# A change to a kernel

A Trainium2 kernel in raw Bass. Each change is traced through the code before it is run; then its result is given, and at the end why.

## The inputs

From the reference program:

~~~python
kernel_name = 'mk_xattn_ffn_d1_seqx_r2_d8ec2c'
~~~

The reference program's inputs, by name, type and shape:

~~~text
x: float32 [8, 100, 512]
ctx_1024: float32 [8, 722, 512]
L0_xattn_in_proj_w: float32 [1536, 512]
L0_xattn_in_proj_b: float32 [1536]
L0_xattn_out_proj_w: float32 [512, 512]
L0_xattn_out_proj_b: float32 [512]
L0_xattn_wq: float32 [512, 512]
L0_xattn_bq: float32 [512]
L0_xattn_wk: float32 [512, 512]
L0_xattn_bk: float32 [512]
L0_xattn_wv: float32 [512, 512]
L0_xattn_bv: float32 [512]
L0_xattn_w1: float32 [2048, 512]
L0_xattn_b1: float32 [2048]
L0_xattn_w2: float32 [512, 2048]
L0_xattn_b2: float32 [512]
L0_xattn_g1: float32 [512]
L0_xattn_be1: float32 [512]
L0_xattn_g2: float32 [512]
L0_xattn_be2: float32 [512]
L0_xattn_g3: float32 [512]
L0_xattn_be3: float32 [512]
L0_ffn_Wg: float32 [512, 8]
L0_ffn_w1: float32 [512, 2048]
L0_ffn_w2: float32 [2048, 512]
~~~

## The kernel

This version passes the check below. Parts that the changes do not touch are left out, as marked.

~~~python
from contextlib import ExitStack
import concourse.bass as bass
from concourse import mybir
F32 = mybir.dt.float32
F32R = mybir.dt.float32r
ALU = mybir.AluOpType
ACT = mybir.ActivationFunctionType
AX = mybir.AxisListType
P = 128
B, T, D = 8, 100, 512
M = 722
FF = 2048
NE = 8
N = B * T
HALF = N // 2
HB = B // 2
KC = D // P
# ... lines 18 to 26 left out
SCALE = 1.0 / float(D) ** 0.5
WARM_UP = 11
U_Q, U_K, U_VO, S_CQ, S_CK, U_A, U_CV = range(7)
# ... lines 30 to 50 left out
POS = {nh: i for i, nh in enumerate(ORDER)}
# ... lines 52 to 58 left out
assert all(POS[n, 0] > at for at, n in SPLIT_AT.items() if n in LAST)
# ... lines 60 to 75 left out
def build(nc, x, ctxt, ctxn, wvo, wts, consts, g3, be3, out):
    with ExitStack() as ctx:
        def sem(name):
            return ctx.enter_context(nc.semaphore(name))
        base = 16512
        at = {}
        for name, size in (("X", 2 * KC * N * 4), ("R1", 2 * KC * N * 4), ("R2", 29696), ("R3", B * D * 4),
                           ("R4", 2 * KC * 724 * 4), ("R5", 2 * MC * D * 4), ("R6", KC * M * 4 + MC * D * 4),
                           ("W", 5 * KC * D * 4), ("C", 2976)):
            at[name] = base
            base += (size + 31) // 32 * 32
        def sb(name, region, offset, shape, dt=F32):
            return nc.alloc_sbuf_tensor_at(name, shape, dt, offset=at[region] + offset)
        HS = KC * HALF * 4
        def halves(name, region, dt=F32R, start=0, step=2 * HS):
            return [sb(name + str(h), region, start + step * h, [P, KC, HALF], dt) for h in range(2)]
        XH = halves("XH", "X")
        XL = halves("XL", "X", start=HS)
        XS = halves("XS", "X", F32)
        XT = halves("XT", "X", F32, HS)
        xn = [sb("xn%d" % h, "X", 2 * HS * h, [T, HB, D]) for h in range(2)]
        qT = halves("qT", "R1", F32)
        kT = halves("kT", "R1", F32, HS)
        AH = halves("AH", "R1")
        AL = halves("AL", "R1", start=HS)
        AT = halves("AT", "R1", F32, HS)
        QH = halves("QH", "R2")
        QL = halves("QL", "R2", start=HS)
        acc = halves("acc", "R2", F32, step=HS)
        tok = sb("tok", "R3", 0, [T, B, D])
        CTS = KC * 724 * 4
        ctH = [sb("ctH0", "R4", 0, [P, KC, 724], F32R), sb("ctH1", "R2", 0, [P, KC, 724], F32R)]
        ctL = [sb("ctL0", "R4", CTS, [P, KC, 724], F32R), sb("ctL1", "R3", 0, [P, KC, 724], F32R)]
        cnH = sb("cnH", "R5", 0, [P, MC, D], F32R)
        cnL = sb("cnL", "R5", MC * D * 4, [P, MC, D], F32R)
        prob = [sb("prob0", "R2", 4 * HS, [T, MC * P]), sb("prob1", "R2", 2 * HS, [T, MC * P])]
# ... lines 112 to 118 stand in the diff
        g3b = sb("g3b", "R5", 0, [P, D])
        be3b = sb("be3b", "R5", 2048, [P, D])
        glog = sb("glog", "R5", 4096, [2 * NE, N])
        outb = sb("outb", "R5", 8192, [T, B, D])
        ctR = sb("ctR", "R6", 0, [P, KC, M])
        cnR = sb("cnR", "R6", KC * M * 4, [P, MC, D])
        wat = [("W", 0), ("W", 16384), ("R6", 0), ("R5", 8192)]
        WH = [sb("WH%d" % i, r, o, [P, KC, D], F32R) for i, (r, o) in enumerate(wat)]
        WL = [sb("WL%d" % i, r, o + 8192, [P, KC, D], F32R) for i, (r, o) in enumerate(wat)]
        WR = sb("WR", "W", 32768, [P, KC, D])
        VH, VL = [sb(name, "R4", o, [P, KC, D], F32R) for name, o in (("VH", 0), ("VL", 8192))]
        OH, OL = [sb(name, "R1", o, [P, KC, D], F32R) for name, o in (("OH", 0), ("OL", 8192))]
        VR, OR = [sb(name, "R2", o, [P, KC, D]) for name, o in (("VR", 0), ("OR", 8192))]
        off = [0]
        def small(name, shape, dt=F32):
            size = 4
            for s in shape[1:]:
                size *= s
            t = sb(name, "C", off[0], shape, dt)
            off[0] += (size + 31) // 32 * 32
            return t
        ident = small("ident", [P, P])
        cst = small("cst", [P, C_ALL])
# ... lines 142 to 156 stand in the diff
        veps = small("veps", [T, HB])
        rstd = small("rstd", [T, B])
        nmr = small("nmr", [T, B])
        nhalf = small("nhalf", [T, HB])
        smx = small("smx", [T, B])
        snb = small("snb", [T, B])
        ssum = small("ssum", [T, B])
        srec = small("srec", [T, B])
        cshift = small("cshift", [T, B])
        gl, gtop, gexp = [sb(name, "R5", o, [T, B, NE]) for name, o in (("gl", 7296), ("gtop", 7552), ("gexp", 7808))]
        gsm = small("gsm", [T, 8, B])
        assert off[0] <= 2976, off[0]
        ps = ctx.enter_context(nc.psum_tensor("ps", [P, 8, 512], F32))
# ... lines 170 to 202 left out
        stats_ready = sem("stats_ready")
        nmr_ready = sem("nmr_ready")
        tok_ready = sem("tok_ready")
        to_tok = sem("to_tok")
        to_feat = sem("to_feat")
        x_affine = sem("x_affine")
        x_high, x_ready = sem("x_high"), sem("x_ready")
        s_scores, s_max, s_exp, s_norm = sem("s_scores"), sem("s_max"), sem("s_exp"), sem("s_norm")
        s_probT, s_probT_sb = sem("s_probT"), sem("s_probT_sb")
        s_att, s_att_high, s_att_low = sem("s_att"), sem("s_att_high"), sem("s_att_low")
        qk_made = sem("qk_made")
        qk_high, qk_low = sem("qk_high"), sem("qk_low")
# ... lines 215 to 222 stand in the diff
        c_att_sb = sem("c_att_sb")
        c_attT, c_attT_high, c_attT_low = sem("c_attT"), sem("c_attT_high"), sem("c_attT_low")
        g_rows, g_rows_sb, g_cols, g_shift = sem("g_rows"), sem("g_rows_sb"), sem("g_cols"), sem("g_shift")
        g_exp, g_weight = sem("g_exp"), sem("g_weight")
        out_ready = sem("out_ready")
        def half(t, h, k):
            return t[h][:, k, :]
        def tokens(t, b):
            return t[b // HB][:, :, b % HB * T:(b % HB + 1) * T]
        def wait_w_low(eng, n, k):
            if n == U_VO:
                eng.wait_ge(vo_low, k + 1)
# ... lines 235 to 253 left out
        def raw(ap):
            return ap.bitcast(F32)
        operand = {}
        for n in range(NU):
            operand[n] = (XH, XL)
# ... lines 259 to 357 left out
                sp.dma_start(out[b], outb[:, b, :]).then_inc(stored, 16)
            last = (KC - 1) * P
            for i, (a, c) in enumerate(((0, last), (last, D))):
                for b in range(HB, B, 2):
                    sp.wait_ge(out_ready, HB * i + b + 2)
                    sp.dma_start(out[b:b + 2, :, a:c].rearrange("b t d -> t b d"),
                                 outb[:, b:b + 2, a:c]).then_inc(stored, 16)
            sp.wait_ge(stored, 16 * B)
        @block.gpsimd
        def _(pool):
            pool.memset(ident[:, :], 0.0).then_inc(pool_step, 1)
            pool.wait_ge(pool_step, 1)
# ... lines 370 to 378 stand in the diff
            pool.memset(cnR[:, MC - 1, :], 0.0).then_inc(pads_set, 1)
            def inverse_deviation(i, h):
                pool.wait_ge(stats_ready, i + 1)
                if i >= 1:
                    pool.wait_ge(rstd_ready, i)
                pool.tensor_scalar(veps[:, :], mv[:, HB * h:HB * (h + 1), 1], EPS, None,
                                   ALU.add).then_inc(pool_step, 1)
                pool.wait_ge(pool_step, i + 3)
                pool.tensor_tensor(rstd[:, HB * h:HB * (h + 1)], veps[:, :], nhalf[:, :],
                                   ALU.pow).then_inc(rstd_ready, 1)
            def split_weights(n, chunks=range(KC)):
                for k in chunks:
                    pool.wait_ge(w_high, KC * LOADED.index(n) + k + 1)
                    pool.tensor_tensor(WL[SLOT[n]][:, k, :], WR[:, k, :], raw(WH[SLOT[n]][:, k, :]),
                                       ALU.subtract).then_inc(w_low_pool, 1)
            def split_cn(b, i):
                pool.wait_ge(cn_high, 3 * b + i + 1)
                pool.tensor_tensor(cnL[:, 2 * i:2 * i + 2, :], cnR[:, 2 * i:2 * i + 2, :],
                                   raw(cnH[:, 2 * i:2 * i + 2, :]), ALU.subtract).then_inc(cn_low_pool, 1)
            def split_o(k):
                pool.wait_ge(o_high, k + 1)
                pool.tensor_tensor(OL[:, k, :], OR[:, k, :], raw(OH[:, k, :]), ALU.subtract).then_inc(o_low_pool, 1)
# ... lines 401 to 428 left out
            for b in range(B):
                pool.tensor_tensor(tok[:, b, :], tok[:, b, :], be3b[0:T, :], ALU.add).then_inc(xres_ready, 1)
# ... lines 431 to 438 left out
        def _(pe):
            def unit(n, h, groups=range(KC)):
                at = POS[n, h]
                mh, ml = operand[n]
                for e in groups:
                    pn, ph = ORDER[at - 1]
# ... lines 445 to 455 left out
                    elif at >= 1:
# ... lines 457 to 460 left out
                    dst = ps[:, bank(n, h, e), 0:HALF]
                    for k in range(KC):
                        if e == 0:
                            wait_operand(pe, n, h, k)
                        if e == 0 and h == 0:
                            wait_w_low(pe, n, k)
                        wh = WH[SLOT[n]][:, k, e * P:(e + 1) * P]
                        wl = WL[SLOT[n]][:, k, e * P:(e + 1) * P]
                        pe.matmul(dst, wh, half(mh, h, k), start=(k == 0), stop=False)
                        pe.matmul(dst, wh, half(ml, h, k), start=False, stop=False)
                        mm = pe.matmul(dst, wl, half(mh, h, k), start=False, stop=(k == KC - 1))
                    mm.then_inc(gemm_done, 1)
            def to_features(i, h, tiles):
                pe.wait_ge(tok_ready, 8 * i + HB * (h + 1))
                if i == 0 and h == 1:
                    pe.wait_ge(vo_low, KC)
                first = 0 if i == 0 and h == 0 else 4
                for k in range(KC):
                    for j in range(HB):
                        mm = pe.transpose(ps[:, first + k, j * T:(j + 1) * T], tiles[:, j, k * P:(k + 1) * P],
                                          ident[0:T, 0:T])
                    mm.then_inc(to_feat, 1)
            def to_tokens(i, h, n, src, chunks=range(KC)):
                for k in chunks:
                    pe.wait_ge(dve_evac, dve_count(n, h, k))
                    if (i, h, k) == (4, 1, KC - 1):
                        pe.wait_ge(out_ready, 2 * HB)
                    for j in range(HB):
                        if k:
                            pass
                        elif i == 2 and h == 0:
                            pe.wait_ge(*((c_exp, B) if j < 2 else (c_probT_low, B)))
                        elif i == 4 and h == 1:
# ... lines 494 to 498 left out
                        mm = pe.transpose(ps[0:T, 4 + j, k * P:(k + 1) * P], src[h][:, k, j * T:(j + 1) * T],
                                          ident[:, :])
                        if k == KC - 1 or (i, h, k) == (4, 1, KC - 2):
                            mm.then_inc(to_tok, 1)
            def self_scores(h):
                pe.wait_ge(act_evac, act_count(U_K, h, KC - 1))
                pe.wait_ge(x_ready, 2 * KC)
                for j in range(HB):
                    cols = slice(j * T, (j + 1) * T)
                    for k in range(KC):
                        mm = pe.matmul(ps[0:T, 4 + h, cols], qT[h][:, k, cols], kT[h][:, k, cols],
                                       start=(k == 0), stop=(k == KC - 1))
                mm.then_inc(s_scores, 1)
            def combine_weights(k):
# ... lines 513 to 517 left out
                for e in range(KC):
# ... lines 519 to 521 left out
                    mm = pe.matmul(dst, VL[:, k, cols], OH[:, k, :], start=False, stop=(k == KC - 1))
                    if k == KC - 1:
                        mm.then_inc(vo_made, 1)
            def combine_bias():
                pe.wait_ge(x_ready, 2 * KC)
                pe.wait_ge(u_o_ready, 1)
                for e in range(KC):
                    mm = pe.matmul(ps[:, 7, e:e + 1], u_o[:, e * P:(e + 1) * P], ones1[:, :], start=True, stop=True)
                mm.then_inc(vo_bias, 1)
            def combine_cross(k):
                wait_w_low(pe, S_CQ, k)
                wait_w_low(pe, S_CK, k)
                qh, ql = WH[SLOT[S_CQ]], WL[SLOT[S_CQ]]
                kh, kl = WH[SLOT[S_CK]], WL[SLOT[S_CK]]
                for e in range(KC):
                    if k == 0:
                        pe.wait_ge(dve_evac, dve_count(U_VO, 1, e))
                    dst, cols = ps[:, e, :], slice(e * P, (e + 1) * P)
                    pe.matmul(dst, qh[:, k, cols], kh[:, k, :], start=(k == 0), stop=False)
                    pe.matmul(dst, qh[:, k, cols], kl[:, k, :], start=False, stop=False)
                    mm = pe.matmul(dst, ql[:, k, cols], kh[:, k, :], start=False, stop=(k == KC - 1))
# ... lines 543 to 557 stand in the diff
                    pe.wait_ge(vob_ready, 1)
                for j in range(HB):
                    mm = pe.transpose(ps[0:T, 6 + h, j * T:(j + 1) * T], sprob[h][:, j, :], ident[0:T, 0:T])
                mm.then_inc(s_probT, 1)
            def self_attend(h):
                pe.wait_ge(s_probT_sb, h + 1)
                for k in range(KC):
                    if h == 0:
                        pe.wait_ge(act_evac, act_count(U_K, 1, k))
                    else:
                        pe.wait_ge(dve_evac, dve_count(U_VO, 0, k))
                    for j in range(HB):
# ... lines 570 to 587 stand in the diff
                if b % HB == 0:
                    pe.wait_ge(dve_evac, dve_count(U_A, b // HB, KC - 1))
                if b == 0:
                    pe.wait_ge(x_ready, 16)
                if b >= 1:
                    pe.wait_ge(c_exp, b)
                pe.wait_ge(pads_set, 3 if b == 0 else 5)
                qh, ql = tokens(AH, b), tokens(AL, b)
                for k in range(KC):
                    pe.wait_ge(ct_low, 2 * b + k // 2 + 1)
                    for i in range(2):
                        ch = ctH[b % 2][:, k, i * MH:i * MH + MW]
                        cl = ctL[b % 2][:, k, i * MH:i * MH + MW]
# ... lines 601 to 603 left out
                        mm = pe.matmul(dst, ql[:, k, :], ch, start=False, stop=(k == KC - 1))
                mm.then_inc(c_scores, 1)
            def cross_prob_transpose(b):
                pe.wait_ge(c_exp, b + 1)
                pe.wait_ge(pads_set, 6 if b == 0 else 7)
                if b == 0:
                    pe.wait_ge(c_col_sb, 1)
                if b >= 1:
                    pe.wait_ge(c_probT_low, b)
                for c in range(MC):
                    mm = pe.transpose(ps[:, 6 + c // 3, (c % 3) * T:(c % 3 + 1) * T],
                                      prob[b % 2][:, c * P:(c + 1) * P], ident[0:T, 0:T])
                mm.then_inc(c_probT, 1)
# ... lines 617 to 629 left out
            def cross_attend_transpose(b):
# ... lines 631 to 635 left out
                for k in range(KC):
                    mm = pe.transpose(ps[:, 3, k * T:(k + 1) * T], utok[:, b % 2, k * P:(k + 1) * P],
                                      ident[0:T, 0:T])
                mm.then_inc(c_attT, 1)
            def gate_rows(h):
                pe.wait_ge(x_ready, 32)
                for k in range(KC):
                    pe.matmul(ps[0:2 * NE, 4 + h, 0:HALF], wgS[:, k, :], half(XH, h, k), start=(k == 0), stop=False)
                    mm = pe.matmul(ps[0:2 * NE, 4 + h, 0:HALF], wgS[:, k, :], half(XL, h, k), start=False,
                                   stop=(k == KC - 1))
                mm.then_inc(g_rows, 1)
            def gate_columns():
                pe.wait_ge(g_rows_sb, 2)
                for b in range(B):
                    mm = pe.matmul(ps[0:T, 6, b * NE:(b + 1) * NE], glog[:, b * T:(b + 1) * T], fold[:, :],
                                   start=True, stop=True)
                mm.then_inc(g_cols, 1)
# ... lines 653 to 662 left out
            unit(U_Q, 0)
            to_features(0, 1, tiles[1])
            unit(U_K, 0)
            unit(U_Q, 1)
            self_scores(0)
            unit(U_K, 1)
            self_prob_transpose(0)
            combine_bias()
            self_scores(1)
            self_attend(0)
            unit(U_VO, 0, [0, 1, 2])
            self_prob_transpose(1)
            unit(U_VO, 0, [3])
# ... lines 676 to 683 stand in the diff
            combine_cross(1)
            combine_cross(2)
# ... lines 686 to 694 stand in the diff
            unit(U_A, 1, [2, 3])
            cross_prob_transpose(0)
            cross_scores(1)
            for b in range(B):
                cross_attend(b)
                if b + 1 < B:
                    cross_prob_transpose(b + 1)
                if b + 2 < B:
                    cross_scores(b + 2)
                else:
                    unit(U_CV, 0, [[0, 1], [2, 3]][b + 2 - B])
                cross_attend_transpose(b)
# ... lines 707 to 747 left out
        def _(act):
            def split_weights(n, k):
# ... lines 750 to 760 left out
                act.activation(WH[SLOT[n]][:, k, :], WR[:, k, :], ACT.Copy).then_inc(w_high, 1)
            def split_ct(b, i):
# ... lines 763 to 767 left out
                act.activation(ctH[b % 2][:, 2 * i:2 * i + 2, 0:M], ctR[:, 2 * i:2 * i + 2, :],
                               ACT.Copy).then_inc(ct_high, 1)
            def split_cn(b, i):
# ... lines 771 to 773 left out
                act.activation(cnH[:, 2 * i:2 * i + 2, :], cnR[:, 2 * i:2 * i + 2, :],
                               ACT.Copy).then_inc(cn_high, 1)
            def unit(n, h, groups=range(KC)):
                for e in groups:
                    src = ps[:, bank(n, h, e), 0:HALF]
# ... lines 779 to 781 left out
                    if kind == "fp32":
                        dst, col = (qT, C_BQ) if n == U_Q else (kT, C_BK)
                        act.activation(half(dst, h, e), src, ACT.Identity,
                                       bias=cst[:, col + e:col + e + 1]).then_inc(act_evac, 1)
                    elif kind == "split":
                        act.activation(half(AH, h, e), src, ACT.Identity, bias=gv[:, e:e + 1]).then_inc(act_evac, 1)
                    elif kind == "relu_bias":
                        col = C_B1 + KC * ((n - U_F) // 2) + e
                        act.activation(half(AT, h, e), src, ACT.Relu, bias=cst[:, col:col + 1])
                        act.activation(half(AH, h, e), src, ACT.Relu,
                                       bias=cst[:, col:col + 1]).then_inc(act_evac, 1)
                    elif kind == "relu":
                        act.activation(half(AH, h, e), src, ACT.Relu).then_inc(act_evac, 1)
# ... lines 795 to 797 left out
            def normalise(i, h, dst):
                act.wait_ge(nmr_ready, 2 * i + h + 1)
                for j in range(HB // 2, HB):
                    b = HB * h + j
                    src = tok[:, b, :] if i in (0, 3) else ps[0:T, 4 + j, :]
                    act.activation(dst[:, j, :], src, ACT.Identity, bias=nmr[:, b:b + 1],
                                   scale=rstd[:, b:b + 1]).then_inc(tok_ready, 1)
            def norm_features(i, h):
                for k in range(KC):
                    act.wait_ge(to_feat, 8 * i + KC * h + (KC if i == 2 else k + 1))
                    src = ps[:, k if (i, h) == (0, 0) else 4 + k, 0:HALF]
                    if i in (0, 3):
                        act.activation(half(XH, h, k), src, ACT.Copy).then_inc(x_high, 1)
                        continue
                    gc, bc = (C_G1, C_E1) if i == 1 else (C_G2, C_E2)
                    gain, shift = cst[:, gc + k:gc + k + 1], cst[:, bc + k:bc + k + 1]
                    if k % 2:
                        act.wait_ge(x_affine, 4 * (i - 1) + 2 * h + k // 2 + 1)
                        act.activation(half(XH, h, k), half(XT, h, k), ACT.Copy).then_inc(x_high, 1)
                        continue
                    act.activation(half(XT, h, k), src, ACT.Identity, bias=shift, scale=gain)
                    act.activation(half(XH, h, k), src, ACT.Identity, bias=shift,
                                   scale=gain).then_inc(x_high, 1)
            def self_exp(h):
                act.wait_ge(s_max, h + 1)
                for j in range(HB):
                    b = HB * h + j
                    ex = act.activation(sprob[h][:, j, :], ps[0:T, 4 + h, j * T:(j + 1) * T], ACT.Exp,
                                        bias=snb[:, b:b + 1], scale=SCALE, accum_out=ssum[:, b:b + 1])
                ex.then_inc(s_exp, 1)
            def self_probT(h):
                act.wait_ge(s_probT, h + 1)
                act.activation(sprobT[h][:, :, :].rearrange("p a b -> p (a b)"), ps[0:T, 6 + h, 0:HALF],
                               ACT.Copy).then_inc(s_probT_sb, 1)
            def self_attended(h):
# ... lines 833 to 842 stand in the diff
                    act.wait_ge(c_probT, b - 1)
                act.activation(prob[b % 2][:, 0:M].rearrange("p (i m) -> p i m", i=2), ps[0:T, 4:6, 0:MH],
                               ACT.Exp, bias=snb[:, b:b + 1], scale=SCALE,
                               accum_out=ssum[:, b:b + 1]).then_inc(c_exp, 1)
            def cross_probT(b):
                act.wait_ge(c_probT, b + 1)
                if b >= 2:
                    act.wait_ge(c_chunk, MC * (b - 1))
                act.activation(ptH[b % 2][:, :].rearrange("p (i m) -> p i m", i=2), ps[:, 6:8, 0:3 * T],
                               ACT.Copy).then_inc(c_probT_high, 1)
            def cross_attended(b):
                act.wait_ge(c_chunk, MC * (b + 1))
# ... lines 855 to 857 left out
                act.activation(utok[:, b % 2, :], ps[0:T, 2, :], ACT.Copy,
                               scale=srec[:, b:b + 1]).then_inc(c_att_sb, 1)
            def cross_attendedT(b):
                act.wait_ge(c_attT, b + 1)
                act.activation(tokens(AH, b), ps[:, 3, 0:KC * T].rearrange("p (k t) -> p k t", k=KC),
                               ACT.Copy).then_inc(c_attT_high, 1)
            tiles = [tok[:, 0:HB, :], tok[:, HB:B, :]]
            tiles2 = [tok2[:, 0:HB, :], tok2[:, HB:B, :]]
            def split_vo(k):
                act.wait_ge(vo_loaded[k], 32)
                act.activation(VH[:, k, :], VR[:, k, :], ACT.Copy).then_inc(v_high, 1)
                act.activation(OH[:, k, :], OR[:, k, :], ACT.Copy).then_inc(o_high, 1)
# ... lines 870 to 875 left out
            norm_features(0, 0)
            split_weights(U_Q, 2)
            split_weights(U_Q, 3)
            for e in range(KC):
                act.wait_ge(vo_made, e + 1)
                act.activation(WH[SLOT[U_VO]][:, e, :], ps[:, 4 + e, :], ACT.Copy).then_inc(vo_high, 1)
            act.wait_ge(consts_loaded, 16)
            act.activation(wgS[:, :, 0:NE], cst[:, C_WG:C_ALL].rearrange("p (k e) -> p k e", k=KC),
                           ACT.Copy).then_inc(small_high, 1)
            normalise(0, 1, tiles[1])
            unit(U_Q, 0)
            norm_features(0, 1)
            unit(U_K, 0)
            split_ct(0, 0)
            unit(U_Q, 1)
            self_exp(0)
            split_ct(0, 1)
            unit(U_K, 1)
            self_probT(0)
            self_exp(1)
            self_attended(0)
            unit(U_VO, 0, [0, 1, 2])
            self_probT(1)
            unit(U_VO, 0, [3])
# ... lines 900 to 907 stand in the diff
            split_cn(0, 2)
            act.wait_ge(qk_made, KC)
# ... lines 910 to 920 stand in the diff
            cross_exp(0)
            unit(U_A, 1, [2, 3])
            cross_probT(0)
            split_ct(2, 0)
            cross_exp(1)
            split_ct(2, 1)
            for b in range(B):
                if b + 1 < B:
                    split_cn(b + 1, 0)
                    split_cn(b + 1, 1)
                cross_attended(b)
                if b + 1 < B:
# ... lines 933 to 946 left out
            norm_features(2, 0)
            unit(U_F, 0)
            normalise(2, 1, xn[1])
            norm_features(2, 1)
# ... lines 951 to 955 left out
            norm_features(3, 0)
# ... lines 957 to 961 left out
            norm_features(3, 1)
            unit(U_M + 2, 0, [2, 3])
            unit(U_M, 1)
            for h in range(2):
                act.wait_ge(g_rows, h + 1)
                act.activation(glog[:, h * HALF:(h + 1) * HALF], ps[0:2 * NE, 4 + h, 0:HALF],
                               ACT.Copy).then_inc(g_rows_sb, 1)
# ... lines 969 to 976 left out
        def _(dve):
# ... lines 978 to 982 left out
            def split_weights(n, k):
                dve.wait_ge(w_high, KC * LOADED.index(n) + k + 1)
                dve.tensor_tensor(WL[SLOT[n]][:, k, :], WR[:, k, :], raw(WH[SLOT[n]][:, k, :]),
                                  ALU.subtract).then_inc(w_low, 1)
            def split_ct(b, i):
                dve.wait_ge(ct_high, 2 * b + i + 1)
                dve.tensor_tensor(ctL[b % 2][:, 2 * i:2 * i + 2, 0:M], ctR[:, 2 * i:2 * i + 2, :],
                                  raw(ctH[b % 2][:, 2 * i:2 * i + 2, 0:M]), ALU.subtract).then_inc(ct_low, 1)
            def split_cn(b, i):
                dve.wait_ge(cn_high, 3 * b + i + 1)
                dve.tensor_tensor(cnL[:, 2 * i:2 * i + 2, :], cnR[:, 2 * i:2 * i + 2, :],
                                  raw(cnH[:, 2 * i:2 * i + 2, :]), ALU.subtract).then_inc(cn_low, 1)
            def unit(n, h, groups=range(KC)):
                for e in groups:
                    src = ps[:, bank(n, h, e), 0:HALF]
# ... lines 998 to 1002 left out
                    if kind == "split":
                        dve.scalar_tensor_tensor(out=half(AL, h, e), in0=src, scalar=gv[:, e:e + 1],
                                                 in1=raw(half(AH, h, e)), op0=ALU.add,
                                                 op1=ALU.subtract).then_inc(dve_evac, 1)
                    elif kind == "relu_bias":
                        dve.tensor_tensor(half(AL, h, e), half(AT, h, e), raw(half(AH, h, e)),
                                          ALU.subtract).then_inc(dve_evac, 1)
                    elif kind == "relu":
                        dve.scalar_tensor_tensor(out=half(AL, h, e), in0=src, scalar=0.0, in1=raw(half(AH, h, e)),
                                                 op0=ALU.max, op1=ALU.subtract).then_inc(dve_evac, 1)
                    elif kind in ("residual", "down_residual"):
                        col = C_CBV if n == U_CV else C_B2
                        bias = vob[:, e:e + 1] if n == U_VO else cst[:, col + e:col + e + 1]
                        dst = XS if kind == "residual" else acc
                        settle(dve.scalar_tensor_tensor(out=half(dst, h, e), in0=src,
                                                        scalar=bias,
                                                        in1=raw(half(XH, h, e)), op0=ALU.add, op1=ALU.add))
                        dve.tensor_tensor(half(dst, h, e), half(dst, h, e), raw(half(XL, h, e)),
                                          ALU.add).then_inc(dve_evac, 1)
                    elif kind == "down_first":
                        dve.tensor_copy(half(acc, h, e), src).then_inc(dve_evac, 1)
                    elif kind == "down_add":
                        dve.wait_ge(dve_evac, dve_count(n - 2, h, e))
                        dve.tensor_tensor(half(acc, h, e), src, half(acc, h, e), ALU.add).then_inc(dve_evac, 1)
# ... lines 1027 to 1029 left out
            def bias_product(u, w, col, n, ready, chunks=range(KC)):
                for k in chunks:
# ... lines 1032 to 1034 left out
                    if k == 0:
                        ins = dve.tensor_scalar(u[:, :], w[:, 0, :], b, None, ALU.mult)
                    else:
                        ins = dve.scalar_tensor_tensor(out=u[:, :], in0=w[:, k, :], scalar=b, in1=u[:, :],
                                                       op0=ALU.mult, op1=ALU.add)
# ... lines 1040 to 1061 left out
            def normalise(i, h, dst):
                dve.wait_ge(rstd_ready, {0: h, 1: 2 + h, 2: 4 + h, 3: 7 + 2 * h}[i] + 1)
                cols = slice(HB * h, HB * (h + 1))
                dve.scalar_tensor_tensor(out=nmr[:, cols], in0=mv[:, cols, 0], scalar=-1.0, in1=rstd[:, cols],
                                         op0=ALU.mult, op1=ALU.mult).then_inc(nmr_ready, 1)
                for j in range(HB // 2):
                    b = HB * h + j
                    src = tok[:, b, :] if i in (0, 3) else ps[0:T, 4 + j, :]
                    dve.tensor_scalar(dst[:, j, :], src, mv[:, b, 0:1], rstd[:, b:b + 1], ALU.subtract,
                                      ALU.mult).then_inc(tok_ready, 1)
            def affine_features(i, h, chunks=(1, 3)):
                gc, bc = (C_G1, C_E1) if i == 1 else (C_G2, C_E2)
                for k in chunks:
                    dve.wait_ge(to_feat, 8 * i + KC * h + (KC if i == 2 else k + 1))
                    dve.tensor_scalar(half(XT, h, k), ps[:, 4 + k, 0:HALF], cst[:, gc + k:gc + k + 1],
                                      cst[:, bc + k:bc + k + 1], ALU.mult, ALU.add).then_inc(x_affine, 1)
# ... lines 1078 to 1086 stand in the diff
                                         ps[0:T, 4 + h, 0:HALF].rearrange("p (j s) -> p j s", j=HB), AX.X, ALU.max))
                dve.tensor_scalar(snb[:, HB * h:HB * (h + 1)], smx[:, HB * h:HB * (h + 1)], -SCALE, None,
                                  ALU.mult).then_inc(s_max, 1)
            def self_normalise(h):
                dve.wait_ge(s_exp, h + 1)
                settle(dve.reciprocal(srec[:, HB * h:HB * (h + 1)], ssum[:, HB * h:HB * (h + 1)]))
                for j in range(HB):
                    b = HB * h + j
                    nm = dve.tensor_scalar(sprob[h][:, j, :], sprob[h][:, j, :], srec[:, b:b + 1], None, ALU.mult)
                nm.then_inc(s_norm, 1)
            def self_attended(h):
                for k in range(KC):
                    dve.wait_ge(s_att_high, KC * h + k + 1)
                    dve.tensor_tensor(half(QL, h, k), ps[:, k, 0:HALF], raw(half(QH, h, k)),
                                      ALU.subtract).then_inc(s_att_low, 1)
            def cross_max(b):
                dve.wait_ge(c_scores, b + 1)
                settle(dve.tensor_reduce(smx[:, b:b + 1], ps[0:T, 4:6, 0:MH], AX.XY, ALU.max))
                settle(dve.tensor_scalar(smx[:, b:b + 1], smx[:, b:b + 1], cshift[:, b:b + 1], -SCALE, ALU.add,
                                         ALU.mult))
                dve.scalar_tensor_tensor(out=snb[:, b:b + 1], in0=cshift[:, b:b + 1], scalar=SCALE,
                                         in1=smx[:, b:b + 1], op0=ALU.mult, op1=ALU.add).then_inc(c_max, 1)
            def cross_probT(b):
                dve.wait_ge(c_probT_high, b + 1)
                dve.tensor_tensor(ptL[b % 2][:, :].rearrange("p (i m) -> p i m", i=2), ps[:, 6:8, 0:3 * T],
                                  raw(ptH[b % 2][:, :].rearrange("p (i m) -> p i m", i=2)),
                                  ALU.subtract).then_inc(c_probT_low, 1)
# ... lines 1114 to 1116 left out
            def cross_attendedT(b):
                dve.wait_ge(c_attT_high, b + 1)
                dve.tensor_tensor(tokens(AL, b), ps[:, 3, 0:KC * T].rearrange("p (k t) -> p k t", k=KC),
                                  raw(tokens(AH, b)), ALU.subtract).then_inc(c_attT_low, 1)
            def last_scale(h, js):
                dve.wait_ge(stats_ready, 7 + 2 * h)
                dve.wait_ge(gb_loaded, 32)
                for j in js:
                    b = HB * h + j
                    z = dve.scalar_tensor_tensor(out=tok2[:, b, :], in0=ps[0:T, 4 + j, :], scalar=mv[:, b, 0:1],
                                                 in1=g3b[0:T, :], op0=ALU.subtract, op1=ALU.mult)
                settle(z)
            def last_residual(h, js):
                dve.wait_ge(rstd_ready, 6 + 2 * h + 1)
                dve.wait_ge(xres_ready, HB * (h + 1))
                for j in js:
                    b = HB * h + j
                    z = dve.scalar_tensor_tensor(out=tok[:, b, :], in0=tok2[:, b, :], scalar=rstd[:, b:b + 1],
                                                 in1=tok[:, b, :], op0=ALU.mult, op1=ALU.add)
                settle(z)
            def last_norm(h, first, second, third):
# ... lines 1138 to 1154 left out
                norm_features(3, h)
                unit(*third, [2, 3])
            def gate_top():
# ... lines 1158 to 1162 left out
                dve.tensor_tensor(gexp[:, :, :], gl[:, :, :], gtop[:, :, 0:1].to_broadcast([T, B, NE]),
                                  ALU.subtract).then_inc(g_shift, 1)
                dve.tensor_tensor(gsm[:, 0, :], gtop[:, :, 1], gtop[:, :, 0], ALU.subtract).then_inc(g_shift, 1)
            def gate_weights():
                dve.wait_ge(g_exp, 1)
                settle(dve.tensor_reduce(gsm[:, 1, :], gexp[:, :, :], AX.X, ALU.add))
                settle(dve.reciprocal(gsm[:, 2, :], gsm[:, 1, :]))
                settle(dve.tensor_tensor(gsm[:, 3, :], gsm[:, 0, :], gsm[:, 2, :], ALU.mult))
                settle(dve.tensor_tensor(gsm[:, 4, :], gsm[:, 2, :], gsm[:, 3, :], ALU.add))
                settle(dve.tensor_scalar(gsm[:, 4, :], gsm[:, 4, :], F32_EPS, None, ALU.max))
                settle(dve.reciprocal(gsm[:, 5, :], gsm[:, 4, :]))
                settle(dve.tensor_tensor(gsm[:, 2, :], gsm[:, 2, :], gsm[:, 5, :], ALU.mult))
                settle(dve.tensor_tensor(gsm[:, 3, :], gsm[:, 3, :], gsm[:, 5, :], ALU.mult))
                dve.tensor_tensor(gsm[:, 6, :], gsm[:, 2, :], gsm[:, 3, :], ALU.add).then_inc(g_weight, 1)
            def finish(h, chunks, before):
                dve.wait_ge(g_weight, 1)
                cols = slice(chunks[0] * P, (chunks[-1] + 1) * P)
                for j in range(HB):
                    b = HB * h + j
                    dve.wait_ge(to_tok, before + j + 1)
                    dve.scalar_tensor_tensor(out=outb[:, b, cols], in0=ps[0:T, 4 + j, cols],
                                             scalar=gsm[:, 6, b:b + 1], in1=tok[:, b, cols], op0=ALU.mult,
                                             op1=ALU.add).then_inc(out_ready, 1)
            tiles = [tok[:, 0:HB, :], tok[:, HB:B, :]]
            tiles2 = [tok2[:, 0:HB, :], tok2[:, HB:B, :]]
            def split_v(k):
                dve.wait_ge(v_high, k + 1)
                dve.tensor_tensor(VL[:, k, :], VR[:, k, :], raw(VH[:, k, :]), ALU.subtract).then_inc(v_low, 1)
            def split_o(k):
                dve.wait_ge(o_high, k + 1)
                dve.tensor_tensor(OL[:, k, :], OR[:, k, :], raw(OH[:, k, :]), ALU.subtract).then_inc(o_low, 1)
# ... lines 1194 to 1201 left out
            norm_features(0, 0)
            for k in range(KC // 2, KC):
                dve.wait_ge(w_high, k + 1)
                dve.tensor_tensor(WL[SLOT[U_Q]][:, k, :], WR[:, k, :], raw(WH[SLOT[U_Q]][:, k, :]),
                                  ALU.subtract).then_inc(w0_low, 1)
            for e in range(KC):
                dve.wait_ge(vo_high, e + 1)
                dve.tensor_tensor(WL[SLOT[U_VO]][:, e, :], ps[:, 4 + e, :], raw(WH[SLOT[U_VO]][:, e, :]),
                                  ALU.subtract).then_inc(vo_low, 1)
# ... lines 1211 to 1213 left out
            norm_features(0, 1)
            dve.wait_ge(small_high, 1)
            dve.tensor_tensor(wgS[:, :, NE:2 * NE], cst[:, C_WG:C_ALL].rearrange("p (k e) -> p k e", k=KC),
                              raw(wgS[:, :, 0:NE]), ALU.subtract).then_inc(small_low, 1)
# ... lines 1218 to 1221 left out
            settle(dve.tensor_tensor(qk[:, :], cst[:, C_CBQ:C_CBQ + KC], cst[:, C_CBK:C_CBK + KC], ALU.mult))
            dve.tensor_reduce(qks[:, 0:1], qk[:, :], AX.X, ALU.add).then_inc(qks_ready, 1)
# ... lines 1224 to 1228 left out
            dve.tensor_tensor(vob[:, :], ps[:, 7, 0:KC], cst[:, C_BO:C_BO + KC], ALU.add).then_inc(vob_ready, 1)
            self_max(1)
            self_attended(0)
            self_normalise(1)
            dve.wait_ge(vob_ready, 1)
            unit(U_VO, 0, [0, 1])
            bias_product(u_k, WR, C_CBQ, S_CK, u_k_ready, [0])
            unit(U_VO, 0, [2])
            bias_product(u_k, WR, C_CBQ, S_CK, u_k_ready, [1])
            unit(U_VO, 0, [3])
            bias_product(u_k, WR, C_CBQ, S_CK, u_k_ready, [2, 3])
            self_attended(1)
            statistics(0, 0)
# ... lines 1242 to 1257 stand in the diff
            split_cn(0, 1)
            split_cn(0, 2)
            for e in range(KC):
                dve.wait_ge(qk_high, e + 1)
                dve.tensor_tensor(WL[SLOT[U_A]][:, e, :], ps[:, e, :], raw(WH[SLOT[U_A]][:, e, :]),
                                  ALU.subtract).then_inc(qk_low, 1)
            affine_features(1, 1)
            norm_features(1, 1)
            unit(U_A, 0)
            unit(U_A, 1, [0])
            split_ct(1, 0)
            unit(U_A, 1, [1])
            dve.wait_ge(c_col, 1)
            dve.tensor_copy(cshift[:, :], ps[0:T, 6, 0:B]).then_inc(c_col_sb, 1)
            dve.wait_ge(c_col_sb, 1)
# ... lines 1273 to 1299 left out
            affine_features(2, 0)
            norm_features(2, 0, [0, 1])
            unit(U_CV, 1, [3])
            norm_features(2, 0, [2, 3])
# ... lines 1304 to 1309 left out
            affine_features(2, 1)
            unit(U_F + 1, 0, [1])
            norm_features(2, 1, [0, 1, 2])
            unit(U_F + 1, 0, [2])
            norm_features(2, 1, [3])
# ... lines 1315 to 1371 left out
~~~

## The check

Each version is built for the chip and then run in the instruction-level simulator with its race detector on. The run must end, and the outputs must be finite and agree with the reference within bounds. A version can fail by a data race, a semaphore race, a deadlock, NaN or inf, wrong values, a read of memory that it has not written, or a refusal by the build. The simulator fills memory that was never written with NaN and refuses most reads of bytes that still belong to an earlier tile.

## Change 1, to the kernel above

~~~diff
--- before.py
+++ after.py
@@ -112,7 +112,7 @@
         ptH = [sb("ptH0", "R3", CTS, [P, MC * T], F32R), sb("ptH1", "R2", 2 * HS + 3072, [P, MC * T], F32R)]
         ptL = [sb("ptL0", "R3", CTS + 2400, [P, MC * T], F32R), sb("ptL1", "R2", 2 * HS + 5472, [P, MC * T], F32R)]
         utok = sb("utok", "R2", 2 * HS + 7872, [T, 2, D])
-        crow = sb("crow", "R3", CTS, [2, N])
+        keyX = [sb("keyX0", "R2", 4 * HS, [P, HALF]), sb("keyX1", "R2", 2 * HS + 7872, [P, HALF])]
         sprob = [sb("sprob%d" % h, "R5", 1600 * h, [T, HB, T]) for h in range(2)]
         sprobT = [sb("sprobT%d" % h, "R5", 3200 + 1600 * h, [T, HB, T]) for h in range(2)]
         tok2 = sb("tok2", "R4", 0, [T, B, D])
@@ -142,15 +142,12 @@
         u_o = sb("u_o", "R2", 16384, [P, D])
         u_q = sb("u_q", "R2", 25600, [P, D])
         u_k = sb("u_k", "R2", 27648, [P, D])
-        keyS = small("keyS", [P, KC, 2], F32R)
         gv = small("gv", [P, 2 * KC])
         qk = small("qk", [P, KC])
-        qks = small("qks", [P, 2])
-        qk2 = small("qk2", [2, 1])
+        qks = small("qks", [P, 1])
         ones1 = small("ones1", [P, 1])
         wgS = small("wgS", [P, KC, 2 * NE], F32R)
         vob = small("vob", [P, KC])
-        ones2 = small("ones2", [2, 1])
         fold = small("fold", [2 * NE, NE])
         bnst = small("bnst", [T, B, 6])
         mv = small("mv", [T, B, 2])
@@ -215,8 +212,8 @@
         u_o_ready, u_q_ready, u_k_ready = sem("u_o_ready"), sem("u_q_ready"), sem("u_k_ready")
         qks_ready = sem("qks_ready")
         gv_made, gv_ready = sem("gv_made"), sem("gv_ready")
-        key_high, key_low = sem("key_high"), sem("key_low")
-        c_row, c_row_sb, c_col, c_col_sb = sem("c_row"), sem("c_row_sb"), sem("c_col"), sem("c_col_sb")
+        key_step, key_ready = sem("key_step"), sem("key_ready")
+        c_col, c_col_sb = sem("c_col"), sem("c_col_sb")
         c_scores, c_max, c_exp, c_rec = sem("c_scores"), sem("c_max"), sem("c_exp"), sem("c_rec")
         c_probT, c_probT_high, c_probT_low = sem("c_probT"), sem("c_probT_high"), sem("c_probT_low")
         c_chunk = sem("c_chunk")
@@ -370,9 +367,7 @@
             pool.affine_select(out=ident[:, :], in_=ident[:, :], compare_op=ALU.not_equal, fill=1.0, base=0,
                                pattern=[[-1, P]], channel_multiplier=1).then_inc(pool_step, 1)
             pool.memset(nhalf[:, :], -0.5)
-            pool.memset(ones2[:, :], 1.0)
             pool.memset(ones1[:, :], 1.0)
-            pool.memset(qks[:, 1:2], 0.0)
             pool.wait_ge(pool_step, 2)
             pool.tensor_tensor(fold[:, :], ident[0:2 * NE, 0:NE], ident[0:2 * NE, NE:2 * NE],
                                ALU.add).then_inc(pool_init, 1)
@@ -543,15 +538,16 @@
                     if k == KC - 1:
                         mm.then_inc(qk_made, 1)
             def combine_cross_bias():
+                pe.wait_ge(tok_ready, 8 + HB)
                 pe.wait_ge(u_q_ready, 1)
                 pe.wait_ge(qks_ready, 1)
                 pe.wait_ge(u_k_ready, 1)
                 for i, u in enumerate((u_k, u_q)):
                     for e in range(KC):
                         at = HALF + KC * i + e
-                        pe.matmul(ps[:, 7, at:at + 1], u[:, e * P:(e + 1) * P], ones1[:, :], start=True, stop=True)
-                at = HALF + 2 * KC
-                pe.matmul(ps[0:2, 7, at:at + 1], qks[:, :], ones1[:, :], start=True, stop=True).then_inc(gv_made, 1)
+                        mm = pe.matmul(ps[:, 7, at:at + 1], u[:, e * P:(e + 1) * P], ones1[:, :], start=True,
+                                       stop=True)
+                mm.then_inc(gv_made, 1)
             def self_prob_transpose(h):
                 pe.wait_ge(s_norm, h + 1)
                 if h == 1:
@@ -570,18 +566,12 @@
                         mm = pe.matmul(ps[:, k, j * T:(j + 1) * T], tok[:, HB * h + j, k * P:(k + 1) * P],
                                        sprobT[h][:, j, :], start=True, stop=True)
                     mm.then_inc(s_att, 1)
-            def key_bias_rows(h):
-                pe.wait_ge(key_low, 1)
+            def key_bias_columns():
                 pe.wait_ge(x_ready, 16)
-                for k in range(KC):
-                    pe.matmul(ps[0:2, 6 + h, 0:HALF], keyS[:, k, :], half(XH, h, k), start=(k == 0), stop=False)
-                    mm = pe.matmul(ps[0:2, 6 + h, 0:HALF], keyS[:, k, :], half(XL, h, k), start=False,
-                                   stop=(k == KC - 1))
-                mm.then_inc(c_row, 1)
-            def key_bias_columns():
-                pe.wait_ge(c_row_sb, 2)
                 for b in range(B):
-                    mm = pe.matmul(ps[0:T, 6, b:b + 1], crow[:, b * T:(b + 1) * T], ones2[:, :],
+                    if b % HB == 0:
+                        pe.wait_ge(key_ready, b // HB + 1)
+                    mm = pe.matmul(ps[0:T, 6, b:b + 1], keyX[b // HB][:, b % HB * T:(b % HB + 1) * T], ones1[:, :],
                                    start=True, stop=True)
                 mm.then_inc(c_col, 1)
             def cross_scores(b):
@@ -676,8 +666,8 @@
             self_attend(1)
             to_tokens(1, 0, U_VO, XS)
             unit(U_VO, 1, [0, 1, 2])
+            combine_cross_bias()
             to_features(1, 0, tiles[0])
-            combine_cross_bias()
             unit(U_VO, 1, [3])
             combine_cross(0)
             to_tokens(1, 1, U_VO, XS)
@@ -686,9 +676,7 @@
             combine_cross(3)
             to_features(1, 1, tiles[1])
             unit(U_A, 0)
-            key_bias_rows(0)
             unit(U_A, 1, [0])
-            key_bias_rows(1)
             cross_scores(0)
             unit(U_A, 1, [1])
             key_bias_columns()
@@ -833,10 +821,6 @@
                 for k in range(KC):
                     act.wait_ge(s_att, KC * h + k + 1)
                     act.activation(half(QH, h, k), ps[:, k, 0:HALF], ACT.Copy).then_inc(s_att_high, 1)
-            def key_bias_rows(h):
-                act.wait_ge(c_row, h + 1)
-                act.activation(crow[:, h * HALF:(h + 1) * HALF], ps[0:2, 6 + h, 0:HALF], ACT.Identity,
-                               bias=qk2[:, :]).then_inc(c_row_sb, 1)
             def cross_exp(b):
                 act.wait_ge(c_max, b + 1)
                 if b >= 2:
@@ -900,8 +884,6 @@
             self_attended(1)
             normalise(1, 0, tiles[0])
             norm_features(1, 0)
-            act.wait_ge(gv_ready, 1)
-            act.activation(keyS[:, :, 0], gv[:, KC:2 * KC], ACT.Copy).then_inc(key_high, 1)
             split_cn(0, 0)
             split_cn(0, 1)
             normalise(1, 1, tiles[1])
@@ -910,11 +892,9 @@
             for e in range(KC):
                 act.activation(WH[SLOT[U_A]][:, e, :], ps[:, e, :], ACT.Copy).then_inc(qk_high, 1)
             norm_features(1, 1)
+            act.wait_ge(gv_ready, 1)
             unit(U_A, 0)
-            act.wait_ge(gv_ready, 2)
             unit(U_A, 1, [0])
-            key_bias_rows(0)
-            key_bias_rows(1)
             split_ct(1, 0)
             unit(U_A, 1, [1])
             split_ct(1, 1)
@@ -1078,9 +1058,23 @@
             def norm_features(i, h, chunks=range(KC)):
                 for k in chunks:
                     dve.wait_ge(x_high, 8 * i + KC * h + k + 1)
+                    if i == 1:
+                        key_product(h, k)
                     src = (half(XT, h, k) if i in (1, 2) else
                            ps[:, k if (i, h) == (0, 0) else 4 + k, 0:HALF])
                     dve.tensor_tensor(half(XL, h, k), src, raw(half(XH, h, k)), ALU.subtract).then_inc(x_ready, 1)
+            def key_product(h, k):
+                key = gv[:, KC + k:KC + k + 1]
+                if k == 0:
+                    if h == 0:
+                        dve.wait_ge(gv_ready, 1)
+                    dve.tensor_scalar(keyX[h][:, :], half(XT, h, 0), key, qks[:, 0:1], ALU.mult,
+                                      ALU.add).then_inc(key_step, 1)
+                    return
+                dve.wait_ge(key_step, (KC - 1) * h + k)
+                dve.scalar_tensor_tensor(out=keyX[h][:, :], in0=half(XT, h, k), scalar=key, in1=keyX[h][:, :],
+                                         op0=ALU.mult, op1=ALU.add
+                                         ).then_inc(key_step if k < KC - 1 else key_ready, 1)
             def self_max(h):
                 dve.wait_ge(s_scores, h + 1)
                 settle(dve.tensor_reduce(smx[:, HB * h:HB * (h + 1)],
@@ -1242,16 +1236,14 @@
             unit(U_VO, 1, [0])
             normalise(1, 0, tiles[0])
             unit(U_VO, 1, [1, 2])
+            dve.wait_ge(gv_made, 1)
+            dve.tensor_copy(gv[:, :], ps[:, 7, HALF:HALF + 2 * KC]).then_inc(gv_ready, 1)
             affine_features(1, 0, [1])
             norm_features(1, 0, [0, 1])
+            affine_features(1, 0, [3])
+            norm_features(1, 0, [2])
             unit(U_VO, 1, [3])
-            dve.wait_ge(gv_made, 1)
-            dve.tensor_copy(gv[:, :], ps[:, 7, HALF:HALF + 2 * KC]).then_inc(gv_ready, 1)
-            dve.tensor_copy(qk2[:, :], ps[0:2, 7, HALF + 2 * KC:HALF + 2 * KC + 1]).then_inc(gv_ready, 1)
-            affine_features(1, 0, [3])
-            norm_features(1, 0, [2, 3])
-            dve.wait_ge(key_high, 1)
-            dve.tensor_tensor(keyS[:, :, 1], gv[:, KC:2 * KC], raw(keyS[:, :, 0]), ALU.subtract).then_inc(key_low, 1)
+            norm_features(1, 0, [3])
             statistics(1, HB)
             split_cn(0, 0)
             normalise(1, 1, tiles[1])
~~~

### Trace

1. The hunks, in order.
- Buffers: `crow` (R3) goes. `keyX0` comes at R2+25600 and `keyX1` at R2+20672, each [P, 400] fp32.
- Small tiles: `keyS`, `qk2`, `ones2` go; `qks` shrinks to [P, 1].
- Semaphores: `key_high`, `key_low`, `c_row`, `c_row_sb` go; `key_step`, `key_ready` come.
- Pool: the memsets of `ones2` and `qks[:, 1:2]` go.
- `combine_cross_bias`: gains a wait on `tok_ready`, drops the qks matmul, and increments `gv_made` on its last matmul (bank 7, columns 400..407).
- `key_bias_rows` goes on PE and ACT; `key_bias_columns` reads `keyX` and writes bank 6.
- PE order: `combine_cross_bias()` moves in front of `to_features(1, 0, ...)`.
- ACT: `gv_ready` is waited once, before `unit(U_A, 0)`.
- DVE: `key_product` enters `norm_features` for i == 1; the gv copy moves ahead of `affine_features(1, 0, [1])`; the units around it are reordered.

2. Do the new tiles overlap live bytes? HS = 6400. `keyX0` occupies R2 25600..27200 and `u_q` occupies 25600..27648. PE reads `u_q` in `combine_cross_bias`. DVE runs `dve.wait_ge(gv_made, 1)` before any `key_product`, and the increment sits on the last of those matmuls, which complete in program order. `keyX0` is therefore free. `keyX1` occupies 20672..22272, inside QL1 (19200..25600), which U_VO half 1 reads. DVE evacuates `unit(U_VO, 1, [3])` before `norm_features(1, 1)`; the unit's own wait is in lines 998 to 1002, left out, but its source is the PSUM result of those reads.

3. What overwrites them later? `prob0` starts at R2+25600. `cross_exp(0)` waits on `c_max`, which DVE posts after `dve.wait_ge(c_col, 1)`, the completion of the matmuls that read both `keyX` tiles. `utok` starts at 20672 and is written later still on ACT, in `cross_attended`. `ptL1` is 18272..20672 and ends exactly where `keyX1` begins. The pad of `prob0` starts at 25600+2888 = 28488, past 27200. No byte clash is left here.

4. Are the `key_step` counts right? For h=0, k=0 makes 1; k=1 waits 1 and makes 2; k=2 waits 2 and makes 3; k=3 waits 3 and posts `key_ready` = 1. For h=1, k=0 makes 4; k=1 waits 3+1 = 4; k=2 waits 5; k=3 waits 6 and posts `key_ready` = 2. Each read of `keyX` follows the completion of its previous write. PE waits 1 at b=0 and 2 at b=4.

5. Does `key_product` read the right x? XT and XL are the same bytes (both start at HS). The product comes after the `x_high` wait and before the in-place subtraction, so XT still holds full x. For even k ACT wrote XT ahead of the XH instruction carrying `x_high`; for odd k the chain is `x_affine`, then `x_high`.

6. Scalars: `gv` is guarded by `dve.wait_ge(gv_ready, 1)`. `qks` was written by DVE itself; PE waits on `qks_ready` before the matmuls behind `gv_made`, which DVE waits on, so that read is ordered too. Both pointer scalars are fp32 and start at partition 0.

7. Arithmetic: summing `keyX` over 128 partitions gives x·key plus the sum of `qks`, which the old two rows also gave after `ones2` added them. In the new matmul K=128, M=100, N=1, all fp32, which is legal.

8. Bank 6 in `key_bias_columns`: `to_features(1, 1)` filled it and ACT read it for k=2. `x_ready` ≥ 16 follows every `x_high` of that round, so the reader has finished. `cross_prob_transpose(0)` waits on `c_col_sb`. `bank()` is left out, so U_A's banks cannot be read off.

9. Bank 7 at the moved call. First, the write: `to_tokens(1, 0)` left banks 4..7 to be read by `normalise(1, 0)` on DVE (4, 5) and ACT (6, 7). `pe.wait_ge(tok_ready, 8 + HB)` is 12, the full count for that half, so the bias matmuls are clear of those readers.

10. Next, the reader of the bias columns. DVE does `dve.wait_ge(gv_made, 1)` and then `dve.tensor_copy(gv[:, :], ps[:, 7, HALF:HALF + 2 * KC])`. What does PE do after posting `gv_made`? It enters `to_features(1, 0, tiles[0])`, whose `pe.wait_ge(tok_ready, 12)` is already met. The `vo_low` wait applies only to i == 0. With `first = 4`, k=0,1,2 write banks 4, 5, 6, and k=3 writes `ps[:, 7, j*T:(j+1)*T]`, columns 0..399 of bank 7.

11. Does anything order these k=3 transposes after the gv copy? `gv_ready` is awaited only by ACT and DVE in the printed code, and `to_features` has no other wait. DVE may still be in `unit(U_VO, 1, [1, 2])` when PE passes. In the other direction DVE waits only on `gv_made`, which precedes the transposes. The pair is unordered both ways: a TensorE write and a VectorE read of bank 7 on the same partitions.

12. Do disjoint columns (0..399 against 400..407) excuse it? The Trainium skill's PSUM page says they do not: a TensorE write with a VectorE read in the same bank and quadrant collides even at disjoint columns, and the hardware does not arbitrate. The old order avoided this: the transposes came first, then the bias matmuls on the same PE, and DVE touched bank 7 (the copy, then `affine_features(1, 0, [3])`) only after `gv_made`. Elsewhere the kernel guards the same shape of case: `pe.wait_ge(out_ready, 2 * HB)` before the last chunk of `to_tokens(4, 1)`, whose columns are disjoint from those `finish` reads.

13. Deadlock: `tok_ready` 12 needs `normalise(1, 0)` on DVE and ACT, which needs only `to_tokens(1, 0)` and `unit(U_VO, 1, [0])`, both issued earlier on PE. `norm_features(1, 0, [2])` before `unit(U_VO, 1, [3])` needs transposes PE issues before that unit. No cycle appears. Hidden pool lines could wait on `gv_ready`; they are not guessed at.

14. Weighing: the byte layout, counts and algebra hold. The fault is bank 7, where `to_features(1, 0)` at k=3 is unordered with the gv copy. Values would probably survive a simulation because the columns differ and the twelve earlier transposes give DVE time, so the remaining doubt is whether the detector needs overlap in time. Forecast: a reported PSUM bank conflict, a data race.

Verdict before the run: it fails with a data race (chance of passing: 27 in 100).

### Result

The version failed with a data race.

~~~text
PsumBankConflict: PSUM bank conflict (core 0): DVE READ(ps) and the earlier PE WRITE(ps) both use PSUM bank 7, partitions 0-31, and nothing orders them: the earlier instruction is PE instruction #483 and engine DVE is only synchronized with PE instructions through #467.
Prior Instruction I-1076 :  PE Matmult out=[dt.float32@ps_set+3884:[[4096, 128], [1, 100]]] in=[dt.float32@ident_117_set:[[128, 100], [1, 100]], dt.float32@tok_75_set+1920:[[4096, 100], [1, 128]]] start_tensor_calc=True stop_tensor_calc=True is_transpose=True tile_size=(128, 128) tile_position=(0, 0)  update:S[to_feat]++1
Current Instruction I-5018 : DVE TensorCopy wait:S[gv_made]>=1 out=[dt.float32@gv_122_set:[[8, 128], [1, 8]]] in=[dt.float32@ps_set+3984:[[4096, 128], [1, 8]]]  update:S[gv_ready]++1
~~~

## Trying a fix

Steps 10 to 12 found this fault: PE instruction #483 (I-1076), a k=3 transpose of `to_features(1, 0)`, against I-5018, the `gv` copy. `gv_made` synchronizes DVE only through #467. The moved call needs `gv_ready` awaited before bank 7 is refilled, as `vob_ready` already guards it in `self_prob_transpose(1)`.

~~~diff
--- before.py
+++ after.py
@@ -472,4 +472,6 @@
                 first = 0 if i == 0 and h == 0 else 4
                 for k in range(KC):
+                    if (i, h, k) == (1, 0, KC - 1):
+                        pe.wait_ge(gv_ready, 1)
                     for j in range(HB):
                         mm = pe.transpose(ps[:, first + k, j * T:(j + 1) * T], tiles[:, j, k * P:(k + 1) * P],
~~~

The wait orders the bank 7 transposes after the completed copy. No cycle is added: DVE needs for that copy only `gv_made` and earlier units, all issued on PE before the wait, and the copy precedes both `affine_features(1, 0, ...)` calls. The copy increments `gv_ready` once, so count 1 is reachable. The doubt left is a hidden fault around `keyX1` or bank 6, whose neighbouring waits and `bank()` are left out. A pass is likelier. Chance of passing: 84 in 100.

The patched version passed the check.

The pass confirms that `gv_ready` closes the reported race without a cycle, and the doubts about `keyX1` and bank 6 produced no failure; the patched version was not run on a chip. This cures the fault and keeps the moved call. It gives up the overlap of the copy with the k=3 transposes and with PE work queued behind them. The forecast's "only `gv_made` and earlier units" is too narrow: DVE also runs `normalise(1, 0, tiles[0])` first, which waits on Pool's `rstd_ready`.

## Why change 1 failed

The deciding rule is the message's, and the Trainium skill's PSUM page agrees: two engines on one bank and quadrant need an order, disjoint columns or not. Before the change the transposes came first on PE, so `gv_made` covered them.

A chip could be harmed: the PSUM page measured such overlaps as `PSUM_COLLISION`, with mostly wrong data for the reader. Whether the twelve transposes to banks 4 to 6 keep the two accesses apart in time was not run.

The trace in hindsight. The forecast was right, and by the real cause; steps 10 to 12 decided it, and they hold. The result settles the doubt in step 14: the checker reports the pair for its missing order, though the columns are disjoint. Step 14's "Values would probably survive a simulation" remains a guess, not run. Its reason that the twelve transposes give DVE time has the message against it, which calls the last k=3 transpose the earlier access and the copy the current one. Step 13 is false where it says that `normalise(1, 0)` needs only `to_tokens(1, 0)` and `unit(U_VO, 1, [0])`: it also waits on Pool's `rstd_ready`, whose call for this half is left out. Step 2 leans on the left-out wait of DVE's `unit`. Step 3 leans on the call of `cross_max(0)`, which is not printed, when it places `c_max` after `dve.wait_ge(c_col, 1)`. Step 8 leaves U_A's banks open. The patched version's pass supports all three only for the check. No second fault showed.

To carry over. When a PE block whose PSUM result another engine reads is moved ahead of other PE writes, look for a wait, or a chain of waits, between that read and each later PE write to the same bank and quadrant, even at disjoint columns. The semaphore that announces the result orders only what PE issued before it.
